# A change to a kernel

A Trainium2 kernel in raw Bass. Each change is traced through the code before it is run; then its result is given, and at the end why.

## The inputs

From the reference program:

~~~python
kernel_name = 'mk_flamingo_gated_d1_seqx_r4_8be621'
~~~

The reference program's inputs, by name, type and shape:

~~~text
x: float32 [16, 128, 512]
ctx_1024: float32 [16, 128, 256]
fside_BxSx2_0: float32 [16, 128, 2]
g_xattn: float32 [1]
g_ffn: float32 [1]
L0_xattn_Wq: float32 [512, 512]
L0_xattn_Wkv: float32 [256, 1024]
L0_xattn_Wout: float32 [512, 512]
L0_xattn_bout: float32 [512]
L0_ffn_gate_w: float32 [16, 512]
L0_ffn_w1: float32 [16, 704, 512]
L0_ffn_w2: float32 [16, 512, 352]
L0_ffn_shared_w1: float32 [1408, 512]
L0_ffn_shared_w2: float32 [512, 704]
~~~

## The kernel

This version passes the check below. Parts that the changes do not touch are left out, as marked.

~~~python
from contextlib import ExitStack
import concourse.bass as bass
from concourse import mybir
F32 = mybir.dt.float32
F32R = mybir.dt.float32r
I32 = mybir.dt.int32
U32 = mybir.dt.uint32
ALU = mybir.AluOpType
ACT = mybir.ActivationFunctionType
AX = mybir.AxisListType
P = 128
BATCHES = 16
D = 512
DC = D // P
CTX = 256
CC = CTX // P
HEADS = 32
HD = D // HEADS
ANG = 8
GROUPS = 8
TOKENS = BATCHES * P
EXPERTS = 16
TOPK = 6
WIDTH = 352
WC = [(0, 128), (128, 128), (256, 96)]
SHARED = 2
BLOCK = 128
SLOTS = 2
CAP = TOKENS + BLOCK
ROWS = EXPERTS * CAP + 2 * BLOCK
BLOCKS = TOKENS * TOPK // BLOCK + EXPERTS
TILES = BLOCKS + BATCHES
STEPS = BLOCKS + SHARED * BATCHES
# ... lines 34 to 73 left out
def need(eng, sem, value):
    if isinstance(value, int) and value <= 0:
        return
    eng.wait_ge(sem, value)
# ... lines 78 to 82 left out
class Chain:
    def __init__(self, eng, sem, per, block):
        self.eng, self.sem, self.per, self.base, self.k = eng, sem, per, block * per, 0
# ... lines 86 to 105 left out
def build(nc, x, ctx_t, pos, wq, wkv, wout, bout, gates, gate_w, w1, w2, cf, out):
# ... lines 107 to 111 left out
    with ExitStack() as whole:
        def sb(stack, name, shape, dt=F32):
            return stack.enter_context(nc.sbuf_tensor(name, shape, dt))
        def twice(stack, raw_name, lo_name, shape):
            with nc.sbuf_tensor(raw_name, shape, F32) as raw:
                pass
            return raw, sb(stack, lo_name, shape, F32R)
        def sem(name):
            return whole.enter_context(nc.semaphore(name))
        bank = [whole.enter_context(nc.psum_tensor(f"bank{i}", [P, 512], F32)) for i in range(8)]
# ... lines 122 to 134 left out
        w_hi_made, w1_made, w2_made = sem("w_hi_made"), sem("w1_made"), sem("w2_made")
# ... lines 136 to 138 left out
        scattered = [sem(f"scattered{j}") for j in range(2)]
# ... lines 140 to 143 left out
        def split_w1(pool, e):
# ... lines 145 to 150 left out
            for d in range(DC):
                pool.wait_ge(w_hi_made, 11 * e + 2 * d + 2)
                for half in range(2):
                    nc.gpsimd.tensor_tensor(w1_lo[d][half][:, s], w1_raw[:, d, halves[half]],
                                            w1_hi[d][half][:, s].bitcast(F32), ALU.subtract).then_inc(w1_made, 1)
        def split_w2(pool, e):
# ... lines 157 to 161 left out
            for c, (_, m) in enumerate(WC):
                nc.gpsimd.tensor_tensor(w2_lo[c][0:m, s], w2_raw[0:m, c, :], w2_hi[c][0:m, s].bitcast(F32),
                                        ALU.subtract).then_inc(w2_made, 1)
        def load_after_split(pool, e):
            pool.wait_ge(w1_made, 8 * e)
            pool.wait_ge(w2_made, 3 * e)
            load_w(nc.gpsimd, e)
        phase_a(nc, sb, sem, bank, const, ident, table, table_dram, table_p, table_in, ends_i, pad_at, pads_out,
                slots_all, y_step, tanh2, scattered, load_w, split_w1, split_w2, load_after_split, twice,
                x, ctx_t, pos, wq, wkv, wout, bout, gates, gate_w, cf, rows, x1_rows, x2_rows)
        phase_b(nc, sb, sem, bank, const, ident, table, table_in, ends_i, pad_at, pads_out, slots_all, y_step, tanh2,
                scattered, split_w1, split_w2, load_after_split, w1_hi, w1_lo, w2_hi, w2_lo, w1_made, w2_made, h_mm, y_mm,
                rows, y_rows, x1_rows, x2_rows, out)
def phase_a(nc, sb, sem, bank, const, ident, table, table_dram, table_p, table_in, ends_i, pad_at, pads_out,
            slots_all, y_step, tanh2, scattered, load_w, split_w1, split_w2, load_after_split, twice,
            x, ctx_t, pos, wq, wkv, wout, bout, gates, gate_w, cf, rows, x1_rows, x2_rows):
    with ExitStack() as st:
# ... lines 179 to 186 left out
        kv_w = [w[:, 2048:4096].rearrange("p (c n) -> p c n", c=CC) for w in (w_hi, w_lo)]
# ... lines 188 to 208 left out
        v_one = two("v_one", [P, HEADS, HD + 1])
# ... lines 210 to 245 left out
        init_done, ones_done = sem("init_done"), sem("ones_done")
# ... lines 247 to 252 left out
        q_mm, k_mm, v_mm = sem("q_mm"), sem("k_mm"), sem("v_mm")
        q_rot, k_rot, q_rope_done, k_rope_done = sem("q_rot"), sem("k_rot"), sem("q_rope_done"), sem("k_rope_done")
        v_done, qt_mm, qt_done, kt_mm, kt_done = (sem(n) for n in ("v_done", "qt_mm", "qt_done", "kt_mm", "kt_done"))
        score_mm, shifted, exp_done, prob_mm, prob_done, pv_mm = (
            sem(n) for n in ("score_mm", "shifted", "exp_done", "prob_mm", "prob_done", "pv_mm"))
# ... lines 258 to 272 left out
        gate_cols, rank_cols = bank[1][:, 0:EXPERTS], bank[1][:, EXPERTS:2 * EXPERTS]
        neg_half, vpos, newt = t("neg_half", [P, 1]), t("vpos", [P, 1]), t("newt", [P, 1])
        newton1, newton2 = sem("newton1"), sem("newton2")
        passed_v, passed_p, passed_sp = sem("passed_v"), sem("passed_p"), sem("passed_sp")
# ... lines 277 to 283 stand in the diff
            return (at(ATTEND), u - back) if u >= back else (at(TAIL), u - back + GROUPS)
        @block.sync
        def _(sp):
            sp.dma_start(x_sb[0][:], x[0]).then_inc(x_in[0], 16)
# ... lines 288 to 292 left out
            def first_pads(experts):
                for e in experts:
                    first = sp.value_load(pad_at[0:1, e:e + 1], min_val=e * CAP, max_val=e * CAP + TOKENS)
                    sp.dma_start(rows[bass.ds(first, P), :], pad_zeros).then_inc(pads_out[0], 16)
            def one_round(at):
                if at(LOAD):
                    b, j, n = at(LOAD)
# ... lines 300 to 312 left out
                if at(PLACE):
# ... lines 314 to 317 left out
                    sp.dma_start(x2_rows[b], row[j][:, 0:D]).then_inc(x2_out[j], 16)
                    if isinstance(b, int) and b == BATCHES - 1:
# ... lines 320 to 323 left out
                        sp.dma_start(table_dram, table_p[0:BLOCKS, :]).then_inc(table_out, 16)
# ... lines 325 to 328 left out
            sp.wait_ge(x1_out, BATCHES * 16)
            for j in range(2):
                sp.wait_ge(x2_out[j], BATCHES // 2 * 16)
        @block.gpsimd
        def _(pool):
            g = nc.gpsimd
            for j in range(2):
                g.memset(v_one[j][:], 1.0).then_inc(ones_done, 1)
# ... lines 337 to 340 left out
            def pairs(out_t, cos, sin, chain, done, b):
# ... lines 342 to 346 left out
                g.tensor_tensor(o[:, :, 1], s[:, :, 0], c[:, :, 1], ALU.add).then_inc(done, 1)
            def rsqrt(stat, y, chain_sem, done, b):
# ... lines 349 to 355 left out
                for k in range(NEWTON):
# ... lines 357 to 360 left out
                    last = g.tensor_tensor(y[:], y[:], newt[:], ALU.mult)
# ... lines 362 to 364 left out
                    else:
                        last.then_inc(done, 1)
                ch.end()
            def scatter(b, j, n):
                waits_apart(pool, passed_p, (slot_done, b + 1), (wrow_done, b + 1))
                for k in range(TOPK):
                    g.indirect_dma_start(rows, bass.IndirectOffsetOnAxis(slots[j][:, k:k + 1], 0), row[j][:], None)\
                        .then_inc(scattered[j], 16)
# ... lines 373 to 378 left out
            def one_round(at):
                if at(PROJECT):
# ... lines 381 to 384 left out
                    pool.wait_ge(k_rot, 2 * (b + 1))
# ... lines 386 to 395 left out
                if at(PLACE):
                    if isinstance(at(PLACE)[0], int) and at(PLACE)[0] == BATCHES - 1:
                        pool.wait_ge(pv_mm, GROUPS * BATCHES)
# ... lines 399 to 404 left out
        def _(act):
# ... lines 406 to 410 left out
            def split_weights(name):
                lo, hi = parts[name]
                act.wait_ge(w_in[name], 16)
                a.activation(w_hi[:, lo:hi], w_raw[:, lo:hi], ACT.Copy).then_inc(w_hi_done, 1)
            def first_work(u):
                if u == 0:
                    split_weights("kv")
                if u == 1:
                    split_weights("o")
                    a.activation(gate_hi[:], gate_raw[:], ACT.Copy).then_inc(w_hi_done, 1)
            def attend(at, u):
                if at(ATTEND):
                    b = at(ATTEND)[0]
                    act.wait_ge(shifted, b * GROUPS + u + 1)
                    a.activation(soft[u % 2][:], soft[u % 2][:], ACT.Exp, scale=SCALE).then_inc(exp_done, 1)
                of, v = earlier(at, u, 1)
                if of:
                    b = of[0]
                    act.wait_ge(prob_mm, b * GROUPS + v + 1)
                    need(act, pv_mm, b * GROUPS + v - 1)
                    a.activation(soft_t[v % 2][:].rearrange("p c n -> p (c n)"), bank[4 + v % 2][:], ACT.Copy)\
                        .then_inc(prob_done, 1)
            def one_round(at):
                for u in range(GROUPS):
                    if at(PROJECT) and u == 0:
                        b = at(PROJECT)[0]
                        act.wait_ge(xt_mm, b + 1)
                        need(act, q_mm, b)
                        a.activation(xt_hi[:].rearrange("p c n -> p (c n)"), bank[0][:], ACT.Copy)\
                            .then_inc(xt_hi_done, 1)
                    if at(TAIL) and u == 3:
# ... lines 442 to 444 left out
                        a.activation(at_hi[:].rearrange("p c n -> p (c n)"), bank[1][:], ACT.Copy)\
                            .then_inc(at_hi_done, 1)
                    if at(PROJECT) and u == 5:
                        b, j, n = at(PROJECT)
                        act.wait_ge(qt_mm, b + 1)
                        need(act, score_mm, (b - 1) * GROUPS)
                        a.activation(q_t[j][:].rearrange("p c n -> p (c n)"), bank[0][:], ACT.Copy)\
# ... lines 452 to 457 stand in the diff
                        a.activation(k_t[j][:, :, 0, :], k4, ACT.Copy, scale=const[:, C_EVEN:C_EVEN + 1])\
# ... lines 459 to 465 stand in the diff
                        need(act, o_mm, b)
                        a.activation(ot[0][:].rearrange("p c n -> p (c n)"), bank[6][:], ACT.Copy)\
                            .then_inc(ot_done[0], 1)
                    if at(TAIL) and u == 1:
                        b = at(TAIL)[0]
                        act.wait_ge(pv_mm, (b + 1) * GROUPS)
                        need(act, o_mm, b)
                        a.activation(ot[1][:].rearrange("p c n -> p (c n)"), bank[7][:], ACT.Copy)\
# ... lines 474 to 490 stand in the diff
                        need(act, c_lo_done, b)
                        a.activation(c_hi[:], c_raw[:], ACT.Copy).then_inc(c_hi_done, 1)
                    if at(TAIL) and u == 7:
# ... lines 494 to 496 left out
                        a.activation(x2_hi[:].rearrange("p c n -> p (c n)"), bank[1][:], ACT.Copy)\
# ... lines 498 to 503 left out
            rounds(act, BATCHES, DEPTH, PEELED, one_round)
        @block.tensor
        def _(pe):
            def three(dst, lhs, rhs, chunks, lhs_at, rhs_at):
                n = 0
                for c in range(chunks):
                    for l, r in ((0, 0), (0, 1), (1, 0)):
                        last = nc.tensor.matmul(dst, lhs_at(lhs[l], c), rhs_at(rhs[r], c),
                                                start=(n == 0), stop=(n == 3 * chunks - 1))
                        n += 1
                return last
            def four_transposes(dst, src):
                for c in range(DC):
                    last = nc.tensor.transpose(dst[:, c * P:(c + 1) * P], src[:, c * P:(c + 1) * P], ident)
                return last
            xt, ct, at_parts, x2 = (xt_hi, xt_lo), (c_hi, c_lo), (at_hi, at_lo), (x2_hi, x2_lo)
            pe.wait_ge(small_in, 16 * 5)
            pe.wait_ge(ones_done, 2)
            def scores(at, u):
                if at(ATTEND):
                    b, j, n = at(ATTEND)
                    if u == 0:
                        pe.wait_ge(qt_done, b + 1)
                        pe.wait_ge(kt_done, 2 * (b + 1))
                    r = 32 * (u % 4)
                    need(pe, shifted, b * GROUPS + u - 1)
                    for c in range(2):
                        ch = 2 * (u // 4) + c
                        last = nc.tensor.matmul(bank[2 + u % 2][:, c * 2 * P:(c + 1) * 2 * P],
# ... lines 533 to 535 left out
                    last.then_inc(score_mm, 1)
            def probs(at, u):
                of, v = earlier(at, u, 1)
                if of:
                    b = of[0]
                    pe.wait_ge(exp_done, b * GROUPS + v + 1)
                    need(pe, prob_done, b * GROUPS + v - 1)
                    for h in range(4):
                        last = nc.tensor.transpose(bank[4 + v % 2][:, h * P:(h + 1) * P], soft[v % 2][:, h, :], ident)
                    last.then_inc(prob_mm, 1)
            def values(at, u):
                of, v = earlier(at, u, 2)
                if of:
                    b, j, n = of
                    pe.wait_ge(prob_done, b * GROUPS + v + 1)
# ... lines 551 to 556 left out
                    for i in range(4):
                        h = (2 * (v // 4) + i // 2) * 8 + (v % 4) * 2 + i % 2
                        last = nc.tensor.matmul(bank[6 + v // 4][32 * i:32 * i + HD + 1, (v % 4) * P:(v % 4 + 1) * P],
                                                v_one[j][:, h, :], soft_t[v % 2][:, i, :], start=True, stop=True)
                    last.then_inc(pv_mm, 1)
# ... lines 562 to 568 stand in the diff
                        pe.wait_ge(w_lo_done, 1)
                    pe.wait_ge(xt_lo_done, b + 1)
                    three(bank[0][:], xt, q_w, DC, lambda t, c: t[:, c, :], lambda w, c: w[:, c, :]).then_inc(q_mm, 1)
                if u == 2:
                    if isinstance(b, int) and b == 0:
                        pe.wait_ge(w_lo_done, 2)
                    pe.wait_ge(c_lo_done, b + 1)
# ... lines 576 to 593 stand in the diff
                    four_transposes(bank[6 + u // 2], ot[u // 2][:].rearrange("p c n -> p (c n)")).then_inc(ot_mm, 1)
            def transpose_values(b, j, n):
                pe.wait_ge(attn_done, b + 1)
                need(pe, x2_lo_done, b)
                need(pe, gexp_done, b)
                four_transposes(bank[1], attn[:].rearrange("p h d -> p (h d)")).then_inc(at_mm, 1)
            def project_out(b, j, n):
# ... lines 601 to 603 left out
                three(bank[1][:], at_parts, o_w, DC, lambda t, c: t[:, c, :], lambda w, c: w[:, c, :])\
                    .then_inc(o_mm, 1)
            def transpose_row(b, j, n):
                pe.wait_ge(row_done, b + 1)
                need(pe, seen_done, b)
                four_transposes(bank[1], row[j]).then_inc(x2_mm, 1)
            def gate_logits(b, j, n):
# ... lines 611 to 613 left out
                three(gate_cols, x2, (gate_hi, gate_lo), DC, lambda t, c: t[:, c, :], lambda w, c: w[:, c, :])\
# ... lines 615 to 622 left out
            def count():
                pe.wait_ge(seen_done, BATCHES)
                nc.tensor.matmul(rank_cols, const[:, C_ONE:C_ONE + P], seen[:], start=True, stop=True)\
                    .then_inc(count_mm, 1)
            def one_round(at):
                for u in range(GROUPS):
# ... lines 629 to 635 left out
                    if at(PROJECT):
                        project(u, *at(PROJECT))
                    if u != 3:
                        probs(at, u)
                    if at(TAIL):
                        if u == 0:
                            tail(u, *at(TAIL))
                        if u == 7:
# ... lines 644 to 649 stand in the diff
                    if at(TAIL) and u == 3:
                        project_out(*at(TAIL))
                    if at(PLACE) and u == 7 and isinstance(at(PLACE)[0], int) and at(PLACE)[0] == BATCHES - 1:
                        count()
            rounds(pe, BATCHES, DEPTH, PEELED, one_round)
        @block.vector
        def _(dve):
            v = nc.vector
            def first_angles():
                dve.wait_ge(small_in, 16 * 5)
                for p in range(2):
                    o = ang[:, 0, :, 4 * p:4 * p + 4]
                    v.tensor_tensor(o, pos_in[:, :, p:p + 1].to_broadcast([P, BATCHES, 4]),
                                    const[:, None, C_FREQ:C_FREQ + 4].to_broadcast([P, BATCHES, 4]), ALU.mult)\
                        .then_inc(angles, 1)
                dve.wait_ge(angles, 2)
                v.tensor_scalar(ang[:, 1], ang[:, 0], TWO_PI / 4, None, ALU.add).then_inc(angles, 1)
                dve.wait_ge(angles, 3)
                v.tensor_scalar(turn[:], ang[:], 1 / TWO_PI, ROUND, ALU.mult, ALU.add).then_inc(angles, 1)
                dve.wait_ge(angles, 4)
                v.tensor_scalar(turn[:], turn[:], -ROUND, None, ALU.add).then_inc(angles, 1)
                dve.wait_ge(angles, 5)
                v.scalar_tensor_tensor(out=ang[:], in0=turn[:], scalar=-TWO_PI_HI, in1=ang[:], op0=ALU.mult, op1=ALU.add)\
                    .then_inc(angles, 1)
                dve.wait_ge(angles, 6)
                v.scalar_tensor_tensor(out=turn[:], in0=turn[:], scalar=-(TWO_PI - TWO_PI_HI), in1=ang[:],
                                       op0=ALU.mult, op1=ALU.add).then_inc(angles, 1)
# ... lines 677 to 681 left out
            def first_work(at, u):
# ... lines 683 to 689 left out
                if at(PROJECT) and at(PROJECT)[0] == 0:
# ... lines 691 to 693 left out
                    if u == 2:
                        for k in range(2):
                            v.memset(bank[6 + k][:], 0.0).then_inc(psum_zeros, 1)
                if at(PROJECT) and at(PROJECT)[0] == 1:
# ... lines 698 to 702 left out
            def rotate(src, cos_o, sin_o, b, done):
                s4 = src.rearrange("p (h a c) -> p h a c", h=HEADS, c=2)
                for k, dst in ((1, cos_o), (0, sin_o)):
                    one = sincos[:, k, bass.ds(b, 1), :].rearrange("p o a -> p (o a)")
                    last = v.tensor_tensor(dst[:].rearrange("p (h a c) -> p h a c", h=HEADS, c=2), s4,
                                           one[:, None, :, None].to_broadcast([P, HEADS, ANG, 2]), ALU.mult)
                    last.then_inc(done, 1)
            def load(u, b, j, n):
                if u == 2:
                    dve.wait_ge(x_in[j], 16 * (n + 1))
# ... lines 713 to 719 stand in the diff
                if u == 6:
                    dve.wait_ge(var1, b + 1)
                    dve.wait_ge(rstd1_done, b + 1)
                    need(dve, xt_mm, b)
                    v.tensor_scalar(xn[:], x_sb[j][:], mean1[:, 0:1], rstd1[:, 0:1], ALU.subtract, ALU.mult)\
                        .then_inc(xn_done, 1)
            def project(u, b, j, n):
                if u == 0:
                    dve.wait_ge(xt_hi_done, b + 1)
                    need(dve, q_mm, b)
                    v.tensor_tensor(xt_lo[:].rearrange("p c n -> p (c n)"), bank[0][:],
                                    xt_hi[:].rearrange("p c n -> p (c n)").bitcast(F32), ALU.subtract)\
                        .then_inc(xt_lo_done, 1)
                if u == 1:
                    dve.wait_ge(q_mm, b + 1)
                    need(dve, qt_mm, b)
                    rotate(bank[0][:], q_cos, q_sin, b, q_rot)
                if u == 2:
                    dve.wait_ge(k_mm, b + 1)
                    need(dve, kt_mm, b)
                    rotate(bank[0][:], k_cos, k_sin, b, k_rot)
            def attend(u, b, j, n):
                dve.wait_ge(score_mm, b * GROUPS + u + 1)
                s3 = bank[2 + u % 2][:].rearrange("p (h n) -> p h n", h=4)
                v.tensor_reduce(smax[u % 2][:], s3, AX.X, ALU.max).then_inc(smax_done, 1)
                dve.wait_ge(smax_done, b * GROUPS + u + 1)
                need(dve, prob_mm, b * GROUPS + u - 1)
                v.tensor_tensor(soft[u % 2][:], s3, smax[u % 2][:, :, None].to_broadcast([P, 4, P]), ALU.subtract)\
                    .then_inc(shifted, 1)
# ... lines 749 to 755 left out
            def tail(u, b, j, n, ch):
                if u in (0, 2):
# ... lines 758 to 763 left out
                    for c in range(2):
                        src, scale = (w.rearrange("p (v a c e) -> p v a c e", v=4, a=2, c=2)[:, :, c]
                                      for w in (bank[6 + k][:], rsum[:, 16 * k:16 * k + 16]))
                        last = v.tensor_tensor(
# ... lines 768 to 771 left out
                        else:
                            last.then_inc(attn_done if k else half_read, 1)
# ... lines 774 to 782 left out
            def residual(b, j, n, ch):
# ... lines 784 to 786 left out
                v.scalar_tensor_tensor(out=x1[:], in0=proj, scalar=tanh2[:, 0:1], in1=x_res[:],
                                       op0=ALU.mult, op1=ALU.add).then_inc(x1_done, 1)
# ... lines 789 to 793 left out
            def gate(u, b, j, n, ch):
# ... lines 795 to 804 left out
                if u == 5:
# ... lines 806 to 820 left out
                    v.tensor_reduce(mask[:], pick[:].rearrange("p k e -> p e k"), AX.X, ALU.add).then_inc(mask_done, 1)
# ... lines 822 to 825 left out
            def place(b, j, n):
# ... lines 827 to 830 left out
                v.tensor_tensor(seen[:], seen[:], mask[:], ALU.add).then_inc(seen_done, 1)
# ... lines 832 to 841 left out
            def block_table():
                last = [0]
                def link(ins):
                    last[0] += 1
                    ins.then_inc(table_chain, 1)
                    dve.wait_ge(table_chain, last[0])
                dve.wait_ge(count_mm, 1)
                link(v.tensor_copy(cnt[:], rank_cols))
                v.tensor_tensor(pad_at[:], cnt[:], const[:, C_CAP:C_CAP + EXPERTS], ALU.add).then_inc(pads_done, 1)
# ... lines 851 to 907 left out
            rounds(dve, BATCHES, DEPTH, PEELED, one_round)
def phase_b(nc, sb, sem, bank, const, ident, table, table_in, ends_i, pad_at, pads_out, slots_all, y_step, tanh2,
            scattered, split_w1, split_w2, load_after_split, w1_hi, w1_lo, w2_hi, w2_lo, w1_made, w2_made, h_mm, y_mm,
            rows, y_rows, x1_rows, x2_rows, out):
    with ExitStack() as st:
        def two(name, shape, dt=F32):
            return [sb(st, f"{name}{j}", shape, dt) for j in range(2)]
        xr = two("xr", [P, ROW])
        pad_row = sb(st, "pad_row", [P, ROW])
# ... lines 917 to 920 left out
        y = two("y", [P, D])
        x1_t, gath = two("x1_t", [P, D]), two("gath", [P, TOPK, D])
        tree, comb, o_t = sb(st, "tree", [P, 3, D]), two("comb", [P, D]), two("o_t", [P, D])
        past, y_slots = sb(st, "past_ce", [P, BATCHES * 8]), sb(st, "y_slots", [P, BATCHES * 8], U32)
# ... lines 925 to 930 left out
        x_mm, x_hi_done, x_lo_done, meta_done = (sem(n) for n in ("x_mm", "xe_hi_done", "xe_lo_done", "meta_done"))
        silu_done, act_done, a_mm, a_hi_done, a_lo_done, y_done = (
            sem(n) for n in ("silu_done", "act_done", "a_mm", "a_hi_done", "a_lo_done", "y_done"))
        pad_zero, act_zero, tree_chain, comb_done = sem("pad_zero"), sem("act_zero"), sem("tree_chain"), sem("comb_done")
# ... lines 935 to 940 stand in the diff
            def static(i):
                return lambda d: (i + d, (i + d) % 2, (i + d) // 2)
            def looped(k, r):
                return lambda d: (2 * k + (r + d), (r + d) % 2, k + (r + d) // 2)
            for i in range(0, LOOP_FROM):
                one_step(i, static(i))
            with eng.Fori(LOOP_FROM // 2, LOOP_TO // 2) as k:
                for r in range(2):
# ... lines 949 to 954 stand in the diff
            return i is None or (0 <= i + d < STEPS and (i + d < BLOCKS or (i + d - BLOCKS) % SHARED == 0))
        def ends_tile(i, d):
            return i is None or (0 <= i + d < STEPS and (i + d < BLOCKS or (i + d - BLOCKS) % SHARED == SHARED - 1))
        def live(i, d):
            return i is None or 0 <= i + d < STEPS
        def routed(i, d):
            return i is None or i + d < BLOCKS
        def tile(i, at, d):
            if i is None or i + d < BLOCKS:
                return at(d)
            t = tile_of(i + d)
            return t, t % 2, t // 2
        @block.sync
        def _(sp):
            def pads(experts):
                for e in experts:
                    first = sp.value_load(pad_at[0:1, e:e + 1], min_val=e * CAP, max_val=e * CAP + TOKENS)
                    sp.dma_start(rows[bass.ds(first, P), :], pad_row[:]).then_inc(pads_out[e // 4], 16)
            def first_row(g):
                return sp.value_load(table[0:1, bass.ds(g * T_N + T_ROW, 1)], min_val=0, max_val=ROWS - BLOCK)
            def load(t, j, n):
                if isinstance(t, int) and t >= BLOCKS:
                    sp.wait_ge(x_mm, t - 1)
                    sp.dma_start(xr[j][:, 0:D], x2_rows[t - BLOCKS]).then_inc(x_in[j], 16)
                    return
                first = first_row(t)
                waits_apart(sp, passed, (x_mm, t - 1), (meta_done, t - 1))
                sp.dma_start(xr[j][:], rows[bass.ds(first, P), :]).then_inc(x_in[j], 16)
            def store(t, j, n):
                waits_apart(sp, passed, (y_done, t + 1))
# ... lines 985 to 989 left out
            for k in range(2):
                sp.wait_ge(scattered[k], 16 * TOPK * BATCHES // 2)
# ... lines 992 to 998 left out
            def one_step(i, at):
                if i == 0:
                    load(2, 0, 1)
                if i is not None and i < 3:
# ... lines 1003 to 1008 left out
                if live(i, -2) and routed(i, -2):
                    store(*at(-2))
                if i is None or starts_tile(i, 1):
                    t, j, n = tile(i, at, 1)
                    if not isinstance(t, int):
                        load(*at(3))
                    elif t + 2 < TILES:
# ... lines 1016 to 1023 stand in the diff
            for j in range(2):
# ... lines 1025 to 1030 stand in the diff
            def find_rows_of_y():
                for n, e in enumerate(range(EXPERTS - 1, 0, -1)):
                    need(pool, slot_chain, 2 * n)
                    nc.gpsimd.tensor_scalar(past[:], slots_all[:], float(e * CAP), y_step[:, e - 1:e],
                                            ALU.is_ge, ALU.mult).then_inc(slot_chain, 1)
                    pool.wait_ge(slot_chain, 2 * n + 1)
                    nc.gpsimd.tensor_tensor(slots_all[:], slots_all[:], past[:], ALU.add).then_inc(slot_chain, 1)
                pool.wait_ge(slot_chain, 2 * (EXPERTS - 1))
                nc.gpsimd.tensor_copy(y_slots[:], slots_all[:]).then_inc(slot_chain, 1)
            for e in range(2, EXPERTS + SHARED):
                if e == 4:
                    find_rows_of_y()
                last = BLOCKS if e == EXPERTS + SHARED - 1 else \
                    pool.value_load(ends_i[0:1, e - 2:e - 1], min_val=1, max_val=BLOCKS)
                waits_apart(pool, passed_pool, (h_mm, last))
                split_w1(pool, e)
                waits_apart(pool, passed_pool, (y_mm, last))
                split_w2(pool, e)
                if e + 1 < EXPERTS + SHARED:
                    load_after_split(pool, e + 1)
            pool.wait_ge(slot_chain, 2 * EXPERTS - 1)
            for j in range(2):
                pool.wait_ge(y_out[j], 16 * BLOCKS // 2)
            for b in range(BATCHES):
                need(pool, comb_done, b - 1)
                for k in range(TOPK):
# ... lines 1057 to 1060 left out
        def _(act_e):
            a = nc.scalar
            def y_out_of_psum(t, j, n):
                act_e.wait_ge(y_mm, t + 1)
                need(act_e, y_out[j], 16 * n)
                a.activation(y[j][:], y_bank[:], ACT.Copy).then_inc(y_done, 1)
            def x_high(t, j, n, before):
                act_e.wait_ge(x_mm, t + 1)
                need(act_e, h_mm, before)
                a.activation(x_hi[j][:].rearrange("p c n -> p (c n)"), x_bank[:], ACT.Copy).then_inc(x_hi_done, 1)
# ... lines 1071 to 1079 left out
            def one_step(i, at):
# ... lines 1081 to 1084 left out
                if starts_tile(i, 1):
# ... lines 1086 to 1088 left out
                    else:
                        before = BLOCKS + SHARED * (t - 1 - BLOCKS)
# ... lines 1091 to 1096 left out
        @block.tensor
        def _(pe):
            def transpose_x(t, j, n):
                pe.wait_ge(x_in[j], 16 * (n + 1))
                need(pe, x_lo_done, t)
                for c in range(DC):
                    last = nc.tensor.transpose(x_bank[:, c * P:(c + 1) * P], xr[j][:, c * P:(c + 1) * P], ident)
                last.then_inc(x_mm, 1)
            w1_reg, w2_reg = pe.alloc_register("w1_columns"), pe.alloc_register("w2_columns")
            def next_w1(i, at):
                if live(i, 0) and routed(i, 0):
                    pe.reg_load(w1_reg, table[0:1, bass.ds(at(0)[0] * T_N + T_W1, 1)])
            def next_w2(i, at):
                if live(i, -1) and routed(i, -1):
                    pe.reg_load(w2_reg, table[0:1, bass.ds(at(-1)[0] * T_N + T_W2, 1)])
            def up(i, at):
                g, j, n = at(0)
                t, jt, nt = tile(i, at, 0)
                if routed(i, 0):
                    cols = bass.ds(pe.snap(w1_reg, min_val=0, max_val=WIDTH), WIDTH)
# ... lines 1117 to 1123 stand in the diff
                    for xx, w in ((x_hi, w1_hi), (x_hi, w1_lo), (x_lo, w1_hi)):
                        for half, to in enumerate((g_bank, u_bank)):
                            last = nc.tensor.matmul(to[:, 0:WIDTH], xx[jt][:, d, :], w[d][half][:, cols],
                                                    start=(d == 0 and xx is x_hi and w is w1_hi),
                                                    stop=(d == DC - 1 and xx is x_lo))
                    if d == 1:
                        next_w2(i, at)
                last.then_inc(h_mm, 1)
            def transpose_act(g, j, n):
                pe.wait_ge(act_done, g + 1)
                need(pe, a_lo_done, g)
                for c in range(3):
                    last = nc.tensor.transpose(a_bank[:, c * P:(c + 1) * P], act[j][:, c * P:(c + 1) * P], ident)
                last.then_inc(a_mm, 1)
            def down(i, at):
                g, j, n = at(-2)
                t, jt, nt = tile(i, at, -2)
                if routed(i, -2):
                    cols = bass.ds(pe.snap(w2_reg, min_val=0, max_val=D), D)
                    first = final = True
# ... lines 1144 to 1157 stand in the diff
                        next_w1(i, at)
                last.then_inc(y_mm, 1)
            pe.wait_ge(table_in, 16)
            def one_step(i, at):
# ... lines 1162 to 1174 left out
        @block.vector
        def _(dve):
            v = nc.vector
            def meta(t, j, n):
                e = dve.value_load(table[0:1, bass.ds(t * T_N + T_EXPERT, 1)], min_val=0, max_val=EXPERTS - 1)
                waits_apart(dve, passed_dve, (act_done, t - 1), (w1_made, 8 * (e + 1)))
# ... lines 1181 to 1192 left out
            def gated(i, at):
                g, j, n = at(0)
                scale = row_w[j][:, 0:1] if routed(i, 0) else tanh2[:, 1:2]
                if routed(i, 0):
                    e = dve.value_load(table[0:1, bass.ds(g * T_N + T_EXPERT, 1)], min_val=0, max_val=EXPERTS - 1)
                    waits_apart(dve, passed_dve, (w2_made, 3 * (e + 1)), (meta_done, g + 1))
# ... lines 1199 to 1202 left out
            def combine(b):
                j, links = b % 2, 3 * b
                dve.wait_ge(gathered[j], 16 * TOPK * (b // 2 + 1))
                dve.wait_ge(x1_in[j], 16 * (b // 2 + 1))
                v.tensor_tensor(tree[:], gath[j][:, 0:3, :], gath[j][:, 3:6, :], ALU.add).then_inc(tree_chain, 1)
                dve.wait_ge(tree_chain, links + 1)
                v.tensor_tensor(tree[:, 0, :], tree[:, 0, :], tree[:, 1, :], ALU.add).then_inc(tree_chain, 1)
                v.tensor_tensor(tree[:, 2, :], tree[:, 2, :], x1_t[j][:], ALU.add).then_inc(tree_chain, 1)
                dve.wait_ge(tree_chain, links + 3)
                v.tensor_tensor(comb[j][:], tree[:, 0, :], tree[:, 2, :], ALU.add).then_inc(comb_done, 1)
            def finish(b):
                j = b % 2
# ... lines 1215 to 1226 stand in the diff
                if starts_tile(i, 1):
                    if routed(i, 1):
                        meta(*at(1))
                    x_low(*tile(i, at, 1))
                if live(i, -1):
# ... lines 1232 to 1239 stand in the diff
    import concourse.bacc as bacc
    from concourse.bass_utils import run_bass_kernel_spmd
    def arr(name):
        return np.asarray(inputs[name])
# ... lines 1244 to 1246 left out
    s1 = arr("L0_ffn_shared_w1").reshape(2, SHARED, WIDTH, D).transpose(1, 0, 2, 3).reshape(SHARED, 2 * WIDTH, D)
# ... lines 1248 to 1250 left out
    s2 = arr("L0_ffn_shared_w2").reshape(D, SHARED, WIDTH).transpose(1, 0, 2)
    w2t = np.concatenate([w2, s2]).transpose(0, 2, 1)
    w2p = np.zeros((w2t.shape[0], 3 * P, D), w2t.dtype)
    w2p[:, :WIDTH] = w2t
    arrays = {
        "x": arr("x"),
        "ctx_t": np.ascontiguousarray(arr("ctx_1024").transpose(0, 2, 1).reshape(BATCHES, CC, P, P).transpose(0, 2, 1, 3)),
# ... lines 1258 to 1261 left out
        "bout": np.ascontiguousarray(np.broadcast_to(arr("L0_xattn_bout"), (P, D))),
# ... lines 1263 to 1275 left out
~~~

## The check

Each version is built for the chip and then run in the instruction-level simulator with its race detector on. The run must end, and the outputs must be finite and agree with the reference within bounds. A version can fail by a data race, a semaphore race, a deadlock, NaN or inf, wrong values, a read of memory that it has not written, or a refusal by the build. The simulator fills memory that was never written with NaN and refuses most reads of bytes that still belong to an earlier tile.

## Change 1, to the kernel above

~~~diff
--- before.py
+++ after.py
@@ -277,7 +277,7 @@
         ot_done, half_read = [sem(f"ot_done{k}") for k in range(2)], sem("half_read")
         ot_mm, psum_zeros = sem("ot_mm"), sem("psum_zeros")
         TAIL_STEPS, GATE_STEPS = 6, 7
-        block = st.enter_context(nc.Block())
+        block = st.enter_context(nc.Block(no_gpsimd_drain=True))
         LOAD, PROJECT, ATTEND, TAIL, PLACE = range(5)
         DEPTH, PEELED = 5, 6
         def earlier(at, u, back):
@@ -452,6 +452,14 @@
                             .then_inc(qt_done, 1)
                     if at(PROJECT) and u == 7:
                         b, j, n = at(PROJECT)
+                        act.wait_ge(v_mm, b + 1)
+                        need(act, pv_mm, (b - 1) * GROUPS)
+                        act.wait_ge(ones_done, 2)
+                        a.activation(v_one[j][:, :, 0:HD], bank[0][:].rearrange("p (h d) -> p h d", h=HEADS),
+                                     ACT.Copy).then_inc(v_done, 1)
+                    attend(at, u)
+                    if at(PROJECT) and u == 5:
+                        b, j, n = at(PROJECT)
                         act.wait_ge(kt_mm, b + 1)
                         need(act, score_mm, (b - 1) * GROUPS)
                         k4 = bank[0][:].rearrange("p (c n) -> p c n", c=DC)
@@ -459,7 +467,6 @@
                             .then_inc(kt_done, 1)
                         a.activation(k_t[j][:, :, 1, :], k4, ACT.Copy, scale=const[:, C_ODD:C_ODD + 1])\
                             .then_inc(kt_done, 1)
-                    attend(at, u)
                     if at(ATTEND) and u == 5:
                         b = at(ATTEND)[0]
                         act.wait_ge(pv_mm, b * GROUPS + 4)
@@ -474,17 +481,9 @@
                             .then_inc(ot_done[1], 1)
                     if at(PROJECT) and isinstance(at(PROJECT)[0], int) and at(PROJECT)[0] == 0:
                         first_work(u)
-                    if at(PROJECT):
-                        b, j, n = at(PROJECT)
-                        if u == 3:
-                            act.wait_ge(v_mm, b + 1)
-                            need(act, pv_mm, (b - 1) * GROUPS)
-                            act.wait_ge(ones_done, 2)
-                            a.activation(v_one[j][:, :, 0:HD], bank[0][:].rearrange("p (h d) -> p h d", h=HEADS),
-                                         ACT.Copy).then_inc(v_done, 1)
                     if at(LOAD) and isinstance(at(LOAD)[0], int) and at(LOAD)[0] == 0 and u == 5:
                         split_weights("q")
-                    if at(LOAD) and u == 4:
+                    if at(LOAD) and u == 7:
                         b, j, n = at(LOAD)
                         act.wait_ge(c_in, 16 * (b + 1))
                         need(act, v_mm, b)
@@ -562,7 +561,7 @@
             def project(u, b, j, n):
                 if u == 0:
                     pe.wait_ge(xn_done, b + 1)
-                    need(pe, kt_done, 2 * b)
+                    need(pe, v_done, b)
                     four_transposes(bank[0], xn).then_inc(xt_mm, 1)
                 if u == 1:
                     if isinstance(b, int) and b == 0:
@@ -576,18 +575,19 @@
                     pe.wait_ge(q_rot, 2 * (b + 1))
                     three(bank[0][:], ct, kv_w, CC, lambda t, c: t[:, c, :], lambda w, c: w[:, c, 0:D])\
                         .then_inc(k_mm, 1)
-                if u == 3:
-                    pe.wait_ge(k_rot, 2 * (b + 1))
-                    three(bank[0][:], ct, kv_w, CC, lambda t, c: t[:, c, :], lambda w, c: w[:, c, D:2 * D])\
-                        .then_inc(v_mm, 1)
                 if u == 4:
                     pe.wait_ge(q_rope_done, b + 1)
-                    pe.wait_ge(v_done, b + 1)
+                    pe.wait_ge(k_rot, 2 * (b + 1))
                     four_transposes(bank[0], q_rope).then_inc(qt_mm, 1)
-                if u == 6:
+            def project_late(u, b, j, n):
+                if u == 5:
                     pe.wait_ge(k_rope_done, b + 1)
                     pe.wait_ge(qt_done, b + 1)
                     four_transposes(bank[0], k_rope).then_inc(kt_mm, 1)
+                if u == 6:
+                    pe.wait_ge(kt_done, 2 * (b + 1))
+                    three(bank[0][:], ct, kv_w, CC, lambda t, c: t[:, c, :], lambda w, c: w[:, c, D:2 * D])\
+                        .then_inc(v_mm, 1)
             def tail(u, b, j, n):
                 if u in (0, 2):
                     pe.wait_ge(ot_done[u // 2], b + 1)
@@ -644,6 +644,8 @@
                             transpose_row(*at(TAIL))
                     if at(PLACE) and u == 1:
                         gate_logits(*at(PLACE))
+                    if at(PROJECT):
+                        project_late(u, *at(PROJECT))
                     if at(PLACE) and u == 6:
                         rank(at(PLACE)[0])
                     values(at, u)
@@ -713,7 +715,7 @@
                     v.bn_stats(stats[:], x_sb[j][:]).then_inc(stats1_done, 1)
                     waits_apart(dve, passed_v, (stats1_done, b + 1), (xn_done, b))
                     v.bn_aggr(mean1[:], stats[:]).then_inc(var1, 1)
-                if u == 5:
+                if u == 7:
                     dve.wait_ge(c_hi_done, b + 1)
                     need(dve, v_mm, b)
                     v.tensor_tensor(c_lo[:], c_raw[:], c_hi[:].bitcast(F32), ALU.subtract).then_inc(c_lo_done, 1)
@@ -935,6 +937,7 @@
         slot_chain = sem("slot_chain")
         passed, passed_pool, passed_dve = sem("passed"), sem("passed_pool"), sem("passed_dve")
         x_bank, g_bank, u_bank, a_bank, y_bank = bank[0:5]
+        y_banks = (bank[5], bank[4])
         block = st.enter_context(nc.Block())
         LOOP_FROM, LOOP_TO = 4, BLOCKS - 4
         def steps(eng, one_step):
@@ -949,6 +952,7 @@
                     one_step(None, looped(k, r))
             for i in range(LOOP_TO, STEPS + 2):
                 one_step(i, static(i))
+        finish_at = {min(BLOCKS + SHARED * (b + 1) + 2, STEPS + 1): b for b in range(BATCHES)}
         def tile_of(i):
             return i if i < BLOCKS else BLOCKS + (i - BLOCKS) // SHARED
         def starts_tile(i, d):
@@ -1016,8 +1020,8 @@
                         load(t + 2, j, n + 1)
                 if i is not None and i >= BLOCKS - 2 and (i - BLOCKS) % 2 == 0 and (i - BLOCKS) // 2 + 1 < BATCHES:
                     load_x1((i - BLOCKS) // 2 + 1)
-                if i is not None and i - 3 >= BLOCKS and ends_tile(i, -2):
-                    b = tile_of(i - 2) - BLOCKS
+                if i is not None and i in finish_at:
+                    b = finish_at[i]
                     sp.wait_ge(y_done, BLOCKS + b + 1)
                     sp.dma_start(out[b], o_t[b % 2][:]).then_inc(o_out[b % 2], 16)
             steps(sp, one_step)
@@ -1025,6 +1029,8 @@
                 sp.wait_ge(o_out[j], 16 * BATCHES // 2)
         @block.gpsimd
         def _(pool):
+            for k in range(2):
+                pool.wait_ge(scattered[k], 16 * TOPK * BATCHES // 2)
             nc.gpsimd.memset(pad_row[:], 0.0).then_inc(pad_zero, 1)
             for j in range(2):
                 nc.gpsimd.memset(act[j][:], 0.0).then_inc(act_zero, 1)
@@ -1117,7 +1123,8 @@
                 else:
                     s = (i - BLOCKS) % SHARED
                     cols = slice(s * WIDTH, (s + 1) * WIDTH)
-                    pe.wait_ge(w1_made, 8 * (EXPERTS + s + 1))
+                    if t == BLOCKS:
+                        pe.wait_ge(w1_made, 8 * (EXPERTS + s + 1))
                 pe.wait_ge(x_lo_done, t + 1)
                 need(pe, act_done, g)
                 for d in range(DC):
@@ -1144,14 +1151,18 @@
                 else:
                     s = (i - 2 - BLOCKS) % SHARED
                     cols = slice(s * D, (s + 1) * D)
-                    pe.wait_ge(w2_made, 3 * (EXPERTS + s + 1))
+                    if t == BLOCKS:
+                        pe.wait_ge(w2_made, 3 * (EXPERTS + s + 1))
                     first, final = s == 0, s == SHARED - 1
                 pe.wait_ge(a_lo_done, g + 1)
-                if first:
+                if routed(i, -2):
                     need(pe, y_done, t)
+                elif first:
+                    need(pe, y_done, t - 1)
+                to = y_bank if routed(i, -2) else y_banks[(t - BLOCKS) % 2]
                 for c, (_, m) in enumerate(WC):
                     for k, (l, w) in enumerate(((a_hi, w2_hi), (a_hi, w2_lo), (a_lo, w2_hi))):
-                        last = nc.tensor.matmul(y_bank[:], l[j][0:m, c, :], w[c][0:m, cols],
+                        last = nc.tensor.matmul(to[:], l[j][0:m, c, :], w[c][0:m, cols],
                                                 start=(first and c == 0 and k == 0),
                                                 stop=(final and c == 2 and k == 2))
                     if c == 0:
@@ -1215,12 +1226,12 @@
                 dve.wait_ge(y_mm, BLOCKS + SHARED * (b + 1))
                 dve.wait_ge(comb_done, b + 1)
                 need(dve, o_out[j], 16 * (b // 2))
-                v.tensor_tensor(o_t[j][:], y_bank[:], comb[j][:], ALU.add).then_inc(y_done, 1)
+                v.tensor_tensor(o_t[j][:], y_banks[j][:], comb[j][:], ALU.add).then_inc(y_done, 1)
             dve.wait_ge(table_in, 16)
             dve.wait_ge(act_zero, 2)
             def one_step(i, at):
-                if i is not None and i - 3 >= BLOCKS and ends_tile(i, -2):
-                    finish(tile_of(i - 2) - BLOCKS)
+                if i is not None and i in finish_at:
+                    finish(finish_at[i])
                 if i == 0:
                     meta(0, 0, 0)
                     x_low(0, 0, 0)
@@ -1232,8 +1243,8 @@
                     a_low(*at(-1))
                 if live(i, 0):
                     gated(i, at)
-                if i is not None and i - 2 >= BLOCKS and (i - 2 - BLOCKS) % SHARED == 0:
-                    combine((i - 2 - BLOCKS) // SHARED)
+                if i is not None and i + 1 in finish_at:
+                    combine(finish_at[i + 1])
             steps(dve, one_step)
 def kernel(**inputs):
     import numpy as np
~~~

### Trace

1. The hunks in order:
- Phase A block gains `no_gpsimd_drain=True`.
- ACT: the v copy moves to u 7 before `attend`; the k_t copies move to u 5 after `attend`; the c_hi copy moves from u 4 to u 7.
- PE: `project` at u 0 needs `v_done, b` in place of `kt_done, 2 * b`; u 4 waits k_rot in place of v_done; kt goes to u 5 and v to u 6, in `project_late`. All of these use bank 0.
- DVE: c_lo moves from u 5 to u 7.
- Phase B: `y_banks = (bank[5], bank[4])`; a new `finish_at`; the SP store follows it.
- Pool waits on `scattered` before its memsets.
- PE waits w1_made and w2_made for shared experts only at `t == BLOCKS`.
- `down` writes the alternate banks with `need(pe, y_done, t - 1)`.
- DVE `finish` reads `y_banks[j]`; `finish` and `combine` follow `finish_at`.

2. Bank 0, one batch b.
- The transpose of xn waits `v_done >= b`, so the last reader of the previous batch is through.
- q waits xt_lo_done. k waits q_rot 2(b+1).
- qT waits q_rope_done and k_rot 2(b+1), so both k rotations have read the bank.
- kT waits k_rope_done and `qt_done, b + 1`.
- v waits `kt_done, 2 * (b + 1)`, which counts both k_t copies.
Every overwrite has the wait for its prior reader. For b=0, `need` skips v_done; nothing precedes. For b=15, v_done ends at 16.

3. Can the new order cycle? Take a round with PROJECT b and ATTEND b-1.
- ACT u 5 makes qt_done before `attend(5)`. `attend(5)` needs shifted from scores(5) and prob_mm from probs(5); PE issues probs, and `project` ahead of it, before `project_late(5)`.
- ACT then waits kt_mm, which PE issues at u 5 once qt_done has come.
- PE u 6 runs probs(6), needing exp_done of v=5 from ACT's `attend(5)`, then waits kt_done from the end of ACT u 5.
- ACT u 6 `attend` needs probs(6), ahead of v on PE.
- ACT u 7 waits v_mm from PE u 6, and values(6) on PE needs prob_done of v=4, produced at ACT u 5.
No printed wait points backward.

4. The c operands: ACT at u 7 waits `v_mm >= b` for LOAD b, meaning the previous batch's v matmul, already waited by the v copy in that ACT step. The c_hi copy sits after `attend(7)`, which needs DVE's shifted for u 7. DVE's c_lo at u 7 waits that c_hi_done. Should DVE run `load(7)` ahead of `attend(7)`, the two would wait on each other. The order in the DVE `one_round` is in the left-out lines, so no fault can be read from the printed ones. The consumer, k at PE u 2 of the next round, waits `c_lo_done, b + 1`, and the later v relies on the same wait.

5. v_one: the ACT write needs pv_mm (b-1)*8, so batches up to b-2 have been read; buffers alternate by j. The reader `values` of batch b starts at u 2 of the next round; `project(0, b+1)` has by then waited `v_done >= b + 1`. Does batch 15, with no following PROJECT, have a wait? PE holds `prob_done, 15*8 + v + 1`, raised by an ACT copy issued a round after the v copy. The Trainium skill calls ScalarE's queue strict FIFO, so that increment comes from a later instruction of the same engine. Lines 551-556 are left out. Ordered by ACT's FIFO; how the detector regards it is a small remaining risk.

6. The drain: with it dropped, scatter DMAs may still read phase A `row[j]` as phase B begins. Pool now waits 16*6*16/2 = 768 on each `scattered` before memsetting pad_row and act. SP already waits the same before its loads, and ACT and DVE work in phase B follows from loaded tiles. Phase A Pool results printed here carry done semaphores that other engines wait on.

7. `finish_at`, with BLOCKS = 12288/128 + 16 = 112 and STEPS = 144: keys are 116 for b=0, 118 for b=1, up to 144 for b=14, then min(146,145) = 145 for b=15. These are distinct, and `steps` runs to 145. `combine` runs at 115, 117, ..., 143, 144. So combine(15) follows finish(14) at step 144 and precedes finish(15) at 145; finish waits comb_done b+1. comb[j] is rewritten by combine(b+2) at a step after finish(b). finish(15) waits y_mm 144; PE's down for slot 143 at step 145 needs a_lo of DVE step 144.

8. The y banks. Tile 112 writes bank 5 with y_done >= 111; bank 5 is outside `bank[0:5]`. Tile 113 writes bank 4 with y_done >= 112. Tile 114 reuses bank 5 with y_done >= 113, which is finish(0). Tile 127 needs 126, which is finish(13). `(t - BLOCKS) % 2` equals finish's `b % 2`. The first matmul of s=0 has start=True, and no other group enters that bank before s=1, so the bits are cleared as the Trainium skill requires on PSUM accumulation.

9. y_done is raised by ACT for 112 blocks and then by DVE. Since tile 112 now waits only 111, could finish(0) provide the 112th count while ACT still reads block 111 from bank 4? finish(0) waits comb_done 1; combine(0) waits gathered; Pool issues gathers only after y_out[j] reaches 16*56 on both; every `store` waits `y_done, t + 1`. So DVE's first increment follows ACT's 112th. The same chain rules out a collision in bank 4.

10. Phase B waiting. SP at 114 handles x1 for b=2, probably after comb_done 1 (that body is left out); combine(0) is at DVE 115. DVE step 115 needs tile 114, which SP loaded at step 111. SP at 116 stores out[0] after x1 for b=3; combine(1) at DVE 117 does not need that store, and finish(2) at 120 needs it only then. PE's slot 116 down, at step 118, needs finish(0) at DVE 116. This proceeds.

11. Removed shared waits: tile 112 visits s=0 and s=1, waiting w1_made 136 and 144, w2_made 51 and 54. The counters only grow and these are the final weights, so later tiles need none.

12. The printed chains hold. The riskiest new access is tile 113 writing bank 4, closed by `need(pe, y_done, t - 1)` together with Pool's `y_out` wait. What remains is DVE's unseen order at u 7 and batch 15's v_one. The forecast is a pass, with deadlock the main alternative.

Verdict before the run: it passes the check (chance of passing: 73 in 100).

### Result

The version passed the check. It also gave the right result on a Trainium2 chip.

## Why change 1 passed

A near version deadlocked:

~~~text
DeadlockException: Deadlock detected!
simulate(): machine quiescent with 25 timeline(s) still parked — deadlock:
  Core 0: ACT waits for PE, PE waits for ACT.
  The program has branches, so an instruction said to be still to come may never run.
  Core 0: ACT is stuck at I-1137 (EventSemapho
~~~

From that version to this one:

~~~diff
--- before.py
+++ after.py
@@ -484,5 +484,5 @@
                     if at(LOAD) and isinstance(at(LOAD)[0], int) and at(LOAD)[0] == 0 and u == 5:
                         split_weights("q")
-                    if at(LOAD) and u == 4:
+                    if at(LOAD) and u == 7:
                         b, j, n = at(LOAD)
                         act.wait_ge(c_in, 16 * (b + 1))
@@ -716,5 +716,5 @@
                     waits_apart(dve, passed_v, (stats1_done, b + 1), (xn_done, b))
                     v.bn_aggr(mean1[:], stats[:]).then_inc(var1, 1)
-                if u == 5:
+                if u == 7:
                     dve.wait_ge(c_hi_done, b + 1)
                     need(dve, v_mm, b)
~~~

The place most easily broken is the c_hi copy. Its `need(act, v_mm, b)` guards c_hi, which the previous batch's v matmul still reads. That matmul now comes last: PE issues it at u 6, after `pe.wait_ge(kt_done, 2 * (b + 1))`, and the k_t copies that raise kt_done run on ACT at u 5.

The near version kept c_hi at `u == 4`. In the round holding LOAD 1 and PROJECT 0, ACT would wait there for v_mm 1. PE cannot issue that v before ACT's qt_done and kt_done of u 5, which stand behind the blocked wait. This matches "ACT waits for PE, PE waits for ACT". The message names no semaphore; the likely pair is v_mm on ACT and qt_done on PE, at `pe.wait_ge(qt_done, b + 1)`.

In the passing version `if at(LOAD) and u == 7:` puts c_hi after the v copy, which has already waited `v_mm, b + 1` for PROJECT's batch, the same count. DVE's c_lo needs c_hi_done, so it moves to u 7 too. Left at u 5 it would hold back the `shifted` increments that ACT's `attend` needs before u 7 (not run). The old code was safe at u 4 because v was issued at u 3. The rule comes from the code's wait order.

The trace in hindsight. The forecast was right. Step 4 decided it, with step 3: c_hi's v_mm count is "already waited by the v copy in that ACT step", and no printed wait points backward. The trace did not try u 4 for comparison. The recounts hold: 112 blocks, 144 steps, 768 on `scattered`, 136 and 144 on w1_made.

Steps 4, 5 and 10 rested on left-out lines: DVE's order at u 7, lines 551-556, and the x1 load body. The simulator run ended without a deadlock, so DVE's order causes none in that run, and the detector accepted batch 15's v_one ordering. The chip gave a right result, which shows one good run there and not every ordering.

To carry over. When a matmul moves later in a software-pipelined round, find every wait on its semaphore and check that no engine reaches one before making the increments that the moved matmul itself waits for.
